# A change to a kernel

A Trainium2 kernel in raw Bass. Each change is traced through the code before it is run; then its result is given, and at the end why.

## The inputs

The reference program's inputs, by name, type and shape:

~~~text
x: float32 [8, 256, 128]
itok_B_0_2: int32 [8]
fside_Bx8_0: float32 [8, 8]
condB_sharedgateprob: float32 [8]
L0_cond_W1: float32 [128, 32]
L0_cond_b1: float32 [32]
L0_cond_v: float32 [32]
L0_ffn_ln1_g: float32 [128]
L0_ffn_ln1_b: float32 [128]
L0_ffn_w1: float32 [512, 128]
L0_ffn_b1: float32 [512]
L0_ffn_ln2_g: float32 [512]
L0_ffn_ln2_b: float32 [512]
L0_ffn_w2: float32 [128, 512]
L0_ffn_b2: float32 [128]
L1_cond_Wg: float32 [8, 128, 512]
L1_cond_Wu: float32 [8, 128, 512]
L1_cond_Wd: float32 [8, 512, 128]
L1_cond_Sg: float32 [128, 512]
L1_cond_Su: float32 [128, 512]
L1_cond_Sd: float32 [512, 128]
L1_ffn_w_gate: int32 [384, 128]
L1_ffn_w_up: int32 [384, 128]
L1_ffn_w_down: int32 [128, 384]
~~~

## The kernel

This version passes the check below. Parts that the changes do not touch are left out, as marked.

~~~python
from contextlib import ExitStack
import concourse.bass as bass
from concourse import mybir
F32 = mybir.dt.float32
F32R = mybir.dt.float32r
BF16 = mybir.dt.bfloat16
I32 = mybir.dt.int32
ALU = mybir.AluOpType
ACT = mybir.ActivationFunctionType
AX_X = mybir.AxisListType.X
P = 128
NEG = -1e30
LN_EPS = 1e-5
CLIP_EPS = 1e-5
QMAX = 127.0
ROUND = 12582912.0
XB_SLOT = 24
EXP_SLOT = 8
GELU_SLOT = 22
CENTRE_SLOT = (23, 23, 25, 27)
NORM_SLOT = (24, 26, 28, 30)
ROUND_SLOT = (25, 27, 29, 31)
TURN_SLOT = (28, 30, 32, 34)
TAKE_SLOT = (29, 31, 33, 35)
END = 39
FIRST_SLOTS = (*((n,) for n in range(33)), (33, 34), (35, 36), (37, 38))
FFN_AT = (5, 7, 8)
LOW_DVE = (0, 1, 2, 6, 8, 14, 15, 21, 22, 31, 32, 34, 37)
LAG = 6
LAST_LAG = 3
RING = 6
EXPERTS_BEFORE = 5
HIGH_PRE = {3: (0, 1, 2), 8: (3, 4, 5), 10: (6, 7, 8), 22: (9, 10, 11), 29: (12, 13, 14)}
LOW_PRE = {4: (0, 1, 2), 11: (3, 4, 5), 13: (6, 7, 8), 28: (9, 10, 11), 34: (12, 13, 14)}
SPLIT_FIRST = {5: (5, 0), 7: (5, 1), 9: (5, 2), 13: (6, 0), 15: (6, 1), 17: (6, 2), 19: (7, 0), 20: (7, 1),
               21: (7, 2), 24: (8, 0), 26: (8, 1), 28: (8, 2)}
def at_least(eng, sem, value):
    if isinstance(value, int) and value <= 0:
        return
    eng.wait_ge(sem, value)
def build(nc, x, itok, fside, sgate, c_w1, c_b1, c_v, ln1_g, ln1_b, w1, b1, ln2_g, ln2_b, w2, b2,
          Wg, Wu, Wd, Sg, Su, Sd, w_gate, w_up, w_down, out):
    B, S, D = x.shape
    A = c_w1.shape[1]
    H = w1.shape[0]
    E, _, F = Wg.shape
    H1 = w_gate.shape[0]
    NX = E + 1
    NB = 2
    TT = NB * S
    NBLK = TT // P
    LB = S // P
    NT = B * S // TT
    FC = F // P
    HC = H // P
    GC = H1 // P
    NE = NX * FC
    WC = 3 * F
    assert D == P and TT == 512 and F == 512 and H == 512
    EXPERTS = [("expert", c) for c in range(NE)]
    MIDDLE = list(EXPERTS)
    for c, at in enumerate(FFN_AT):
        MIDDLE.insert(at, ("ffn", c))
    FFN = [("ffn", c) for c in range(GC)]
    SEQ = [EXPERTS] + [MIDDLE] * (NT - 2) + [EXPERTS + FFN] + [FFN]
    BASE = [sum(len(q) for q in SEQ[:t]) for t in range(NT + 2)]
    CHUNKS = BASE[NT + 1]
    TILE_OF = [t for t in range(NT + 1) for _ in SEQ[t]]
    def group(g):
        t = TILE_OF[g]
        kind, c = SEQ[t][g - BASE[t]]
        return (t, c // FC) if kind == "expert" else (t - 1, "ffn")
    FIRST_OF, LAST_OF = {}, {}
# ... lines 74 to 76 left out
    BANK = {k: 1 if k == (NT - 2, "ffn") else 0 if k[1] == "ffn" else k[1] % 2 for k in FIRST_OF}
    TAKEN = {k: n + 1 for n, k in enumerate(sorted(LAST_OF, key=LAST_OF.get))}
    def bank_free(k):
        earlier = [q for q in FIRST_OF if BANK[q] == BANK[k] and FIRST_OF[q] < FIRST_OF[k]]
        return TAKEN[max(earlier, key=FIRST_OF.get)] if earlier else 0
    DUE = []
# ... lines 83 to 92 left out
    def by_dve(g):
        t = TILE_OF[g]
        return g - BASE[t] in (low_dve_first if t == 0 else LOW_DVE)
# ... lines 96 to 99 left out
    with ExitStack() as ctx:
        def sb(name, shape, dt=F32):
            return ctx.enter_context(nc.sbuf_tensor(name, shape, dt))
        def psum(name, shape, dt=F32):
            return ctx.enter_context(nc.psum_tensor(name, shape, dt))
        def sem(name):
            return ctx.enter_context(nc.semaphore(name))
        gate_ps = psum("gate_ps", [P, 2, TT])
        up_ps = psum("up_ps", [P, 2, TT])
        down_ps = psum("down_ps", [P, 2, TT])
        bank_a = psum("bank_a", [P, 512])
        bank_b = psum("bank_b", [P, 512])
        wx_hi = sb("wx_hi", [P, NX, WC], F32R)
        wx_lo = sb("wx_lo", [P, NX, WC], F32R)
        wf_hi = sb("wf_hi", [P, 3, H1], F32R)
        wf_lo = sb("wf_lo", [P, 3, H1], F32R)
        stage = sb("stage", [P, 2, WC])
        w1q = sb("w1q", [P, H], BF16)
        w2q = sb("w2q", [P, HC, D], BF16)
        cw1 = sb("cw1", [P, A])
# ... lines 120 to 122 left out
        g1_bc = sb("g1_bc", [P, D])
        be1_bc = sb("be1_bc", [P, D])
        b1_bc = sb("b1_bc", [P, H])
        g2_bc = sb("g2_bc", [P, H])
        be2_bc = sb("be2_bc", [P, H])
        b2_bc = sb("b2_bc", [P, D])
        itok_bc = sb("itok_bc", [P, B], I32)
        fs_bc = sb("fs_bc", [P, B, E])
        sg_bc = sb("sg_bc", [P, B])
        ident = sb("ident", [P, P])
        ident_bf = sb("ident_bf", [P, P], BF16)
        mask = sb("mask", [P, 3, LB, S], BF16)
        neg_sel = sb("neg_sel", [NB, NB, P], F32R)
        ones = sb("ones", [P, P])
        half = sb("half", [P, NBLK])
        magic = sb("magic", [P, 2])
        cnt_base = sb("cnt_base", [P, 3, LB])
# ... lines 140 to 145 left out
        absum = sb("absum", [P, 2])
        wdeq = sb("wdeq", [P, 2])
# ... lines 148 to 187 left out
        x1_all = sb("x1_all", [P, NT * NBLK, D])
        xT_hi = sb("xT_hi", [P, TT], F32R)
        xT_lo = sb("xT_lo", [P, TT], F32R)
        silu = sb("silu", [P, 3, TT])
        prod = silu
        h_hi = sb("h_hi", [P, RING, TT], F32R)
        h_lo = sb("h_lo", [P, RING, TT], F32R)
        acc = sb("acc", [P, TT])
        neg_f32 = acc[0:NB, 0:NB * P].rearrange("p (b q) -> p b q", b=NB)
        y_hi = sb("y_hi", [P, TT], F32R)
        y_lo = sb("y_lo", [P, TT], F32R)
        small_in = sem("small_in")
        first_in = sem("first_in")
        raw_in = [sem(f"raw_in{n}") for n in range(2)]
        const_ok = sem("const_ok")
        scal_ok = sem("scal_ok")
        wsum_ok = sem("wsum_ok")
        wmean_ok = sem("wmean_ok")
        wq_ok = sem("wq_ok")
        wqT_ok = sem("wqT_ok")
        wqT_read = sem("wqT_read")
        deq_ok = sem("deq_ok")
        wfT_ok = sem("wfT_ok")
        wfhi_ok = sem("wfhi_ok")
        wflo_ok = sem("wflo_ok")
        whi_ok = sem("whi_ok")
        wlo_ok = sem("wlo_ok")
        x_in = sem("x_in")
        itok_in = sem("itok_in")
        xaT_ok = sem("xaT_ok")
# ... lines 218 to 230 left out
        neg_ok = sem("neg_ok")
# ... lines 232 to 283 left out
        def low_done(g):
            mine = sum(by_dve(n) == by_dve(g) for n in range(g + 1))
            return (lo_dve_ok if by_dve(g) else lo_pool_ok), mine
        def slots_at(t, pos):
            return FIRST_SLOTS[pos] if t == 0 else (pos,)
        block = ctx.enter_context(nc.Block())
        def expert_dma(eng, e):
            st = stage[:, e % 2, :]
            wg_, wu_, wd_ = (Wg[e], Wu[e], Wd[e]) if e < E else (Sg, Su, Sd)
            eng.dma_start(st[:, 0:F], wg_).then_inc(raw_in[e % 2], 16)
            eng.dma_start(st[:, F:2 * F], wu_).then_inc(raw_in[e % 2], 16)
            eng.dma_start(st[:, 2 * F:].rearrange("p (c d) -> p c d", c=FC),
                          wd_.rearrange("(c p) d -> p c d", p=P)).then_inc(raw_in[e % 2], 16)
        def expert_split(eng, e, parts=3):
            eng.wait_ge(whi_ok, 3 * e + parts)
            eng.wait_ge(wlo_ok, 3 * e + parts)
        @block.sync
        def _(sp):
            def store_tile(t):
                sp.wait_ge(read_ok, TAKEN[t, "ffn"])
                rows = slice(t * NBLK, (t + 1) * NBLK)
                sp.dma_start(out_tiles[:, rows, :], x1_all[:, rows, :]).then_inc(stored, 16)
            def load_tile(t):
                sp.wait_ge(x1_ok, t)
                sp.wait_ge(bar_ok, t)
                sp.dma_start(xin[:, :, 0:D], x_tiles[:, t * NBLK:(t + 1) * NBLK, :]).then_inc(x_in, 16)
                sp.dma_start(itok_r[:, :], itok[t * NB:(t + 1) * NB].rearrange("(b o) -> b o", o=1))\
                    .then_inc(itok_in, 16)
            sp.dma_start(xin[:, :, 0:D], x_tiles[:, 0:NBLK, :]).then_inc(x_in, 16)
            sp.dma_start(stage[:, 0, 0:H].rearrange("p (c d) -> p c d", c=HC),
                         w1.rearrange("(c p) d -> p c d", p=P)).then_inc(raw_in[0], 16)
            sp.dma_start(stage[:, 0, H:2 * H], w2).then_inc(raw_in[0], 16)
            sp.dma_start(itok_r[:, :], itok[0:NB].rearrange("(b o) -> b o", o=1)).then_inc(itok_in, 16)
            sp.dma_start(itok_bc[:, :], itok.partition_broadcast(P)).then_inc(first_in, 16)
            for n, wsrc in enumerate((w_gate, w_up)):
                sp.dma_start(stage[:, 1, n * H1:(n + 1) * H1].bitcast(I32).rearrange("p (c d) -> p c d", c=GC),
                             wsrc.rearrange("(c p) d -> p c d", p=P)).then_inc(raw_in[1], 16)
            sp.dma_start(stage[:, 1, 2 * H1:3 * H1].bitcast(I32), w_down).then_inc(raw_in[1], 16)
            sp.dma_start(fs_bc[:, :, :], fside.partition_broadcast(P)).then_inc(small_in, 16)
            sp.dma_start(sg_bc[:, :], sgate.partition_broadcast(P)).then_inc(small_in, 16)
            for dst, src in ((g1_bc, ln1_g), (be1_bc, ln1_b), (b1_bc, b1), (g2_bc, ln2_g),
                             (be2_bc, ln2_b), (b2_bc, b2)):
                sp.dma_start(dst[:, :], src.partition_broadcast(P)).then_inc(small_in, 16)
            for e in range(NX):
                if e == 0:
                    sp.wait_ge(wq_ok, 2)
                elif e == 1:
                    sp.wait_ge(wfT_ok, 3)
                else:
                    expert_split(sp, e - 2)
                expert_dma(sp, e)
                if e == EXPERTS_BEFORE + 1:
                    load_tile(1)
            for t in range(1, NT - 1):
                load_tile(t + 1)
                store_tile(t - 1)
            store_tile(NT - 2)
            store_tile(NT - 1)
            sp.wait_ge(stored, 16 * NT)
        def raw_count(e):
            return 16 * ((2, 3)[e % 2] + 3 * (e // 2 + 1))
        @block.gpsimd
        def _(pool):
            pool.memset(half[:, :], -0.5).then_inc(const_ok, 1)
            pool.memset(magic[:, 0:1], ROUND)
            pool.memset(magic[:, 1:2], -ROUND)
# ... lines 350 to 373 left out
            pool.affine_select(out=mask[:, 1], in_=mask[:, 1], compare_op=ALU.is_ge, fill=NEG, base=0,
                               pattern=[[P, LB], [-1, S]], channel_multiplier=1).then_inc(const_ok, 1)
            pool.affine_select(out=mask[:, 2], in_=mask[:, 2], compare_op=ALU.not_equal, fill=NEG, base=0,
                               pattern=[[P, LB], [-1, S]], channel_multiplier=1).then_inc(const_ok, 1)
            pool.wait_ge(first_in, 16 * 4)
            for b in range(NB):
                pool.tensor_copy(vsel[:, b, b:b + 1], vcol[:, :]).then_inc(const_ok, 1)
            def split_low(e, part):
                cols = slice(part * F, (part + 1) * F)
                pool.wait_ge(whi_ok, 3 * e + part + 1)
                pool.tensor_tensor(wx_lo[:, e, cols], stage[:, e % 2, cols], wx_hi[:, e, cols].bitcast(F32),
                                   ALU.subtract).then_inc(wlo_ok, 1)
            def layer0(slot, t):
                if slot == 1:
                    at_least(pool, itok_in, 16 * t + 16)
                    at_least(pool, mrow_ok, t)
                    pool.tensor_copy(kind_r[:, 2:3], itok_r[:, :]).then_inc(bar_step, 1)
                    at_least(pool, bar_step, 5 * t + 1)
                    pool.tensor_scalar(kind_r[:, 0:1], kind_r[:, 2:3], 0.0, None, ALU.is_equal)\
                        .then_inc(bar_step, 1)
                    pool.tensor_scalar(kind_r[:, 1:2], kind_r[:, 2:3], 1.0, None, ALU.is_equal)\
                        .then_inc(bar_step, 1)
                    at_least(pool, bar_step, 5 * t + 3)
                    pool.tensor_scalar(bar_r[:, 0:2], kind_r[:, 0:2], 1.0, -NEG, ALU.subtract, ALU.mult)\
                        .then_inc(bar_step, 1)
                    pool.tensor_tensor(kind_r[:, 3:4], kind_r[:, 0:1], kind_r[:, 1:2], ALU.add)\
                        .then_inc(bar_step, 1)
                    at_least(pool, bar_step, 5 * t + 5)
                    pool.tensor_scalar(bar_r[:, 2:3], kind_r[:, 3:4], NEG, None, ALU.mult).then_inc(bar_ok, 1)
                    at_least(pool, scal_ok, 6)
                    at_least(pool, diff_ok, NB * t)
                if slot in (2, 3, 4):
                    for n in (2 * slot - 4, 2 * slot - 3):
                        b, k = n // 3, n % 3
                        ins = pool.tensor_scalar(kind_id[:, b, k, :], ident_bf[:, :], kind_all[:, k, t * NB + b:t * NB + b + 1],
                                                 None, ALU.mult)
                    ins.then_inc(kind_ok, 1)
                if slot == 11:
                    pool.wait_ge(v1_step, 3 * t + 3)
                    at_least(pool, ln1_ok, t)
                    pool.tensor_tensor(v1[:, 3, :], v1[:, 2, :], half[:, :], ALU.pow).then_inc(rstd1_ok, 1)
                    pool.wait_ge(rstd1_ok, t + 1)
                    pool.tensor_tensor(a1[:, :], v1[:, 3, :], rden[:, :], ALU.mult).then_inc(a1_ok, 1)
                if slot == XB_SLOT:
                    at_least(pool, pool_ok, NB * t + NB)
                    pool.tensor_tensor(xb, xb, b2_bc[:, :].unsqueeze(1).to_broadcast([P, NBLK, D]), ALU.add)\
                        .then_inc(xb_ok, 1)
                if slot == 13:
                    at_least(pool, am1_step, 3 * t + 3)
                    at_least(pool, z_ok, NBLK * t)
                    at_least(pool, wmean_ok, 2)
                    pool.tensor_scalar(rs1[:, :], am1[:, 1, :], wdeq[:, 0:1], None, ALU.mult).then_inc(rs1_ok, 1)
                if slot == 22:
                    pool.wait_ge(v2_ok, t + 1)
                    at_least(pool, ln2_ok, NBLK * t)
                    pool.tensor_tensor(a2[:, :], v2[:, :], half[:, :], ALU.pow).then_inc(a2_ok, 1)
                if slot == 34:
                    at_least(pool, am2_step, 12 * t + 12)
                    at_least(pool, x1_ok, t)
                    pool.tensor_scalar(rs2[:, :], am2[:, 1, :], wdeq[:, 1:2], None, ALU.mult).then_inc(rs2_ok, 1)
                if slot == 38:
                    at_least(pool, x1_ok, t + 1)
                    pool.tensor_copy(x1_all[:, t * NBLK:(t + 1) * NBLK, :], x1[:, :, :]).then_inc(x1kept, 1)
            def low(g):
                pool.wait_ge(hi_ok, g + 1)
                pool.tensor_tensor(h_lo[:, g % RING, :], prod[:, g % 3, :], h_hi[:, g % RING, :].bitcast(F32),
                                   ALU.subtract).then_inc(lo_pool_ok, 1)
            def tile(t, ahead):
                for pos in range(len(SEQ[t])):
                    g = BASE[t] + pos
                    if g >= 1 and not by_dve(g - 1):
                        low(g - 1)
                    if ahead is not None:
                        for slot in slots_at(t, pos):
                            layer0(slot, ahead)
                    if t == 0 and pos in SPLIT_FIRST:
                        split_low(*SPLIT_FIRST[pos])
            for slot in range(END):
                if slot == XB_SLOT:
                    pool.wait_ge(small_in, 16 * 8)
                layer0(slot, 0)
                for n in LOW_PRE.get(slot, ()):
                    split_low(n // 3, n % 3)
            for t in range(NT):
                tile(t, t + 1 if t + 1 < NT else None)
            for g in range(BASE[NT] - 1, CHUNKS):
# ... lines 460 to 462 left out
        def _(act):
            def split_high(e, part):
                cols = slice(part * F, (part + 1) * F)
                if part == 0:
                    act.wait_ge(raw_in[e % 2], raw_count(e))
                act.activation(wx_hi[:, e, cols], stage[:, e % 2, cols], ACT.Copy).then_inc(whi_ok, 1)
            def layer0(slot, t):
                if slot == 1:
                    act.wait_ge(xaT_ok, t + 1)
                    act.activation(xT[:, :], bank_a[:, :], ACT.Copy).then_inc(xT_ok, 1)
                if slot == 3:
                    act.wait_ge(attn_ok, t + 1)
                    act.activation(tanhT[:, :], bank_b[0:A, :], ACT.Tanh, bias=cb1[:, 0:1]).then_inc(tanh_ok, 1)
                if slot == 8:
                    act.wait_ge(scol_ok, t + 1)
                    for b in range(NB):
                        bank = (bank_a, bank_b)[b]
                        act.wait_ge(diff_ok, NB * t + b + 1)
                        for l in range(LB):
                            ins = act.activation(pT[:, b, l, :], bank[:, l * S:(l + 1) * S], ACT.Exp,
                                                 bias=scol[:, b * LB + l:b * LB + l + 1])
                        ins.then_inc(p_ok, 1)
                if slot == 14:
                    act.wait_ge(am1_step, 3 * t + 3)
                    for j in range(NBLK):
                        ins = act.activation(lnx[:, j, :], lnx[:, j, :], ACT.Identity, bias=magic[:, 0:1],
                                             scale=am1[:, 2, j:j + 1])
                    ins.then_inc(q1f_ok, 1)
                    act.wait_ge(q1f_ok, t + 1)
                    at_least(act, q2ps_ok, NBLK * t)
                    act.activation(q1[:, :, :], lnx[:, :, :], ACT.Identity, bias=magic[:, 1:2]).then_inc(q1_ok, 1)
                if slot == 16:
                    act.wait_ge(q1ps_ok, t + 1)
                    act.activation(q1T[:, :], bank_a[:, 0:TT // 2].bitcast(BF16), ACT.Copy).then_inc(q1T_ok, 1)
                if slot == GELU_SLOT:
                    for j in range(NBLK):
                        act.wait_ge(z_ok, NBLK * t + j + 1)
                        act.activation(hid[:, j, :], hid[:, j, :], ACT.Gelu).then_inc(gelu_ok, 1)
                for j in range(NBLK):
                    if slot == ROUND_SLOT[j]:
                        act.wait_ge(am2_step, 12 * t + 3 * j + 3)
                        act.activation(hid[:, j, :], hid[:, j, :], ACT.Identity, bias=magic[:, 0:1],
                                       scale=am2[:, 2, j:j + 1]).then_inc(q2f_ok, 1)
                        act.wait_ge(q2f_ok, NBLK * t + j + 1)
                        at_least(act, q2ps_ok, NBLK * (t - 1) + j + 1)
                        act.activation(q2[:, j, :], hid[:, j, :], ACT.Identity, bias=magic[:, 1:2])\
                            .then_inc(q2_ok, 1)
                    if slot == TAKE_SLOT[j]:
                        act.wait_ge(q2ps_ok, NBLK * t + j + 1)
                        act.activation(q2T[:, j, :], (bank_a, bank_b)[j % 2][:, 0:TT // 2].bitcast(BF16),
                                       ACT.Copy).then_inc(q2T_ok, 1)
                if slot == END:
                    act.wait_ge(x1T_ps, t + 1)
                    at_least(act, up_ok, BASE[t])
                    act.activation(xT_hi[:, :], bank_b[:, :], ACT.Copy).then_inc(xhi_ok, 1)
            def high(g):
                act.wait_ge(prod_ok, g + 1)
                at_least(act, down_ok, g - RING + 1)
                act.activation(h_hi[:, g % RING, :], prod[:, g % 3, :], ACT.Copy).then_inc(hi_ok, 1)
# ... lines 522 to 526 left out
            def mixture_high(t):
                act.wait_ge(read_ok, TAKEN[t, NX - 1])
                act.wait_ge(up_ok, BASE[t + 1])
                act.activation(y_hi[:, :], acc[:, :], ACT.Copy).then_inc(yhi_ok, 1)
            def tile(t, ahead):
                for pos in range(len(SEQ[t])):
                    g = BASE[t] + pos
                    if pos >= 1:
                        high(g - 1)
                    if ahead is not None and pos == GELU_SLOT:
                        layer0(pos, ahead)
                    gate_silu(g)
                    if t > 0 and pos == 2:
                        mixture_high(t - 1)
                    if ahead is not None and pos != GELU_SLOT:
                        for slot in slots_at(t, pos):
                            layer0(slot, ahead)
                    if t == 0 and pos in SPLIT_FIRST:
                        split_high(*SPLIT_FIRST[pos])
                if ahead is not None:
                    layer0(END, ahead)
                high(BASE[t + 1] - 1)
            act.dma_start(cw1[:, :], c_w1).then_inc(first_in, 16)
            act.dma_start(cb1[:, :], c_b1.rearrange("(a o) -> a o", o=1)).then_inc(first_in, 16)
            act.dma_start(vcol[:, :], c_v.rearrange("(a o) -> a o", o=1)).then_inc(first_in, 16)
            act.wait_ge(const_ok, 1)
            act.activation(warm[:, :], half[:, 0:1], ACT.Exp)
            for slot in range(END + 1):
                if slot == 3:
                    act.wait_ge(const_ok, 9)
                    act.activation(neg_sel[:, :, :], neg_f32, ACT.Copy).then_inc(neg_ok, 1)
                    act.wait_ge(first_in, 16 * 4)
                layer0(slot, 0)
                if slot == 10:
                    act.wait_ge(wfT_ok, 3)
                    for n in range(3):
                        ins = act.activation(wf_hi[:, n, :], (gate_ps[:, 0], gate_ps[:, 1], up_ps[:, 0])[n][:, 0:H1],
                                             ACT.Copy)
                    ins.then_inc(wfhi_ok, 1)
                for n in HIGH_PRE.get(slot, ()):
                    split_high(n // 3, n % 3)
            for t in range(NT):
                tile(t, t + 1 if t + 1 < NT else None)
            mixture_high(NT - 1)
# ... lines 571 to 573 left out
        @block.vector
        def _(dve):
            def kinds():
                dve.wait_ge(first_in, 16 * 4)
                dve.tensor_copy(itok_f[:, :], itok_bc[:, :]).then_inc(scal_ok, 2)
                dve.wait_ge(scal_ok, 2)
                for k in range(2):
                    dve.tensor_scalar(kind_all[:, k, :], itok_f[:, :], float(k), None, ALU.is_equal)\
                        .then_inc(scal_ok, 1)
                dve.wait_ge(scal_ok, 4)
                dve.tensor_scalar(kind_all[:, 2, :], kind_all[:, 0, :], -1.0, 1.0, ALU.mult, ALU.add)\
                    .then_inc(scal_ok, 1)
                dve.wait_ge(scal_ok, 5)
                dve.tensor_tensor(kind_all[:, 2, :], kind_all[:, 2, :], kind_all[:, 1, :], ALU.subtract)\
                    .then_inc(scal_ok, 1)
            def counts():
                dve.wait_ge(const_ok, 21)
                dve.wait_ge(scal_ok, 6)
                dve.tensor_tensor(cnt_all[:, :, :], kind_all[:, 0, :].unsqueeze(2).to_broadcast([P, B, LB]),
                                  cnt_base[:, 0, :].unsqueeze(1).to_broadcast([P, B, LB]), ALU.mult)\
                    .then_inc(scal_ok, 1)
                for k in (1, 2):
                    dve.wait_ge(scal_ok, 5 + 2 * k)
                    dve.tensor_tensor(cnt_tmp[:, :, :], kind_all[:, k, :].unsqueeze(2).to_broadcast([P, B, LB]),
                                      cnt_base[:, k, :].unsqueeze(1).to_broadcast([P, B, LB]), ALU.mult)\
                        .then_inc(scal_ok, 1)
                    dve.wait_ge(scal_ok, 6 + 2 * k)
                    dve.tensor_tensor(cnt_all[:, :, :], cnt_all[:, :, :], cnt_tmp[:, :, :], ALU.add)\
                        .then_inc(scal_ok, 1)
            def mixture_scalars():
                dve.wait_ge(small_in, 16 * 8)
                dve.tensor_scalar(one_m_sg[:, :], sg_bc[:, :], -1.0, 1.0, ALU.mult, ALU.add).then_inc(scal_ok, 1)
                dve.tensor_copy(coef_all[:, :, E], sg_bc[:, :]).then_inc(scal_ok, 1)
                dve.wait_ge(scal_ok, 13)
                dve.tensor_tensor(coef_all[:, :, 0:E], fs_bc[:, :, :],
                                  one_m_sg[:, :].unsqueeze(2).to_broadcast([P, B, E]), ALU.mult)\
                    .then_inc(scal_ok, 1)
                dve.wait_ge(scal_ok, 14)
            def sum_weights():
                dve.wait_ge(raw_in[0], 32)
                for n in range(2):
                    ins = dve.tensor_reduce(absum[:, n:n + 1], stage[:, 0, n * H:(n + 1) * H], AX_X, ALU.add,
                                            apply_absolute_value=True)
                ins.then_inc(wsum_ok, 1)
            def quantise_weights():
                dve.wait_ge(wsum_ok, 2)
                dve.tensor_scalar(wdeq[:, :], down_ps[:, 0, 0:2], 1.0 / (H * D), CLIP_EPS, ALU.mult, ALU.max)\
                    .then_inc(wmean_ok, 1)
                dve.wait_ge(wmean_ok, 1)
                dve.reciprocal(wscale[:, :], wdeq[:, :]).then_inc(wmean_ok, 1)
                dve.wait_ge(wmean_ok, 2)
                raw = stage[:, 0, 0:2 * H].rearrange("p (n h) -> p n h", n=2)
                for n in range(2):
                    dve.tensor_scalar(raw[:, n, :], raw[:, n, :], wscale[:, n:n + 1], 1.0, ALU.mult, ALU.min)\
                        .then_inc(wmean_ok, 1)
                for n in range(2):
                    dve.wait_ge(wmean_ok, 3 + n)
                    dve.tensor_scalar(raw[:, n, :], raw[:, n, :], -1.0, ROUND, ALU.max, ALU.add)\
                        .then_inc(wmean_ok, 1)
                for n in range(2):
                    dve.wait_ge(wmean_ok, 5 + n)
                    dve.tensor_scalar(q2[:, n, :], raw[:, n, :], ROUND, None, ALU.subtract).then_inc(wq_ok, 1)
            def transposed_quantised():
                dve.wait_ge(wqT_ok, 1)
                dve.tensor_copy(w1q[:, :], down_ps[:, 0, 0:H // 2].bitcast(BF16)).then_inc(wqT_read, 1)
                dve.wait_ge(wqT_ok, 2)
                dve.tensor_copy(w2q[:, :, :], down_ps[:, 1, 0:H // 2].bitcast(BF16)
                                .rearrange("p (c d) -> p c d", c=HC)).then_inc(wqT_read, 1)
            def dequantise_ffn1():
                dve.wait_ge(raw_in[1], 48)
                dve.tensor_scalar(stage[:, 1, 0:3 * H1], stage[:, 1, 0:3 * H1].bitcast(I32), 1.0 / 127.0, None,
                                  ALU.mult).then_inc(deq_ok, 1)
            def ffn1_low():
                dve.wait_ge(wfhi_ok, 1)
                for n in range(3):
                    ins = dve.tensor_tensor(wf_lo[:, n, :], (gate_ps[:, 0], gate_ps[:, 1], up_ps[:, 0])[n][:, 0:H1],
                                            wf_hi[:, n, :].bitcast(F32), ALU.subtract)
                ins.then_inc(wflo_ok, 1)
            def layer0(slot, t):
                if slot == 4:
# ... lines 654 to 681 left out
                pooled = [(bank_a, bank_b)[j // LB][:, (j % LB) * (D + 1):(j % LB + 1) * (D + 1)]
                          for j in range(NBLK)]
                if slot == 10:
                    dve.wait_ge(pool_ok, NB * t + NB)
                    for b in range(NB):
                        ins = dve.tensor_tensor(
                            den[:, b * LB:(b + 1) * LB].unsqueeze(2),
# ... lines 689 to 696 left out
                if slot == 11:
# ... lines 698 to 706 left out
                    dve.wait_ge(v1_step, 3 * t + 2)
                    dve.tensor_scalar(v1[:, 2, :], v1[:, 1, :], LN_EPS, None, ALU.add).then_inc(v1_step, 1)
                    at_least(dve, x1kept, t)
                    at_least(dve, xhi_ok, t)
                    for j in range(NBLK):
                        ins = dve.scalar_tensor_tensor(out=lnx[:, j, :], in0=pooled[j][:, 0:D], scalar=mv[:, j, 0:1],
                                                       in1=g1_bc[:, :], op0=ALU.subtract, op1=ALU.mult)
                    ins.then_inc(ln1_mid, 1)
# ... lines 715 to 789 left out
            def low(g):
                dve.wait_ge(hi_ok, g + 1)
                dve.tensor_tensor(h_lo[:, g % RING, :], prod[:, g % 3, :], h_hi[:, g % RING, :].bitcast(F32),
                                  ALU.subtract).then_inc(lo_dve_ok, 1)
# ... lines 794 to 813 left out
            def mixture_low(t):
                dve.wait_ge(yhi_ok, t + 1)
                dve.tensor_tensor(y_lo[:, :], acc[:, :], y_hi[:, :].bitcast(F32), ALU.subtract).then_inc(ylo_ok, 1)
# ... lines 817 to 826 left out
            def tile(t, ahead):
                for pos in range(len(SEQ[t])):
                    g = BASE[t] + pos
                    if g >= 2:
                        take(DUE[g - 2], DUE[g - 1])
                    if g >= 1 and by_dve(g - 1):
                        low(g - 1)
                    if ahead is not None and pos == GELU_SLOT:
                        layer0(pos, ahead)
                    multiply(g)
                    if t > 0 and pos == 3:
                        mixture_low(t - 1)
                    if ahead is not None and pos != GELU_SLOT:
                        for slot in slots_at(t, pos):
                            layer0(slot, ahead)
                if ahead is not None:
                    layer0(END, ahead)
            for slot in range(END + 1):
                if slot == 0:
                    sum_weights()
                    kinds()
                    quantise_weights()
                    counts()
                    dequantise_ffn1()
                layer0(slot, 0)
                if slot == 6:
                    transposed_quantised()
                    mixture_scalars()
                if slot == 14:
                    ffn1_low()
            for t in range(NT):
                tile(t, t + 1 if t + 1 < NT else None)
# ... lines 859 to 867 left out
        def _(pe):
            def mean_weights():
                pe.wait_ge(wsum_ok, 1)
                pe.matmul(down_ps[:, 0, 0:2], ones[:, :], absum[:, :], start=True, stop=True).then_inc(wsum_ok, 1)
            def transpose_ffn0():
                pe.wait_ge(wq_ok, 2)
                for n in range(2):
                    bank = down_ps[:, n, 0:H // 2].bitcast(BF16)
                    for c in range(HC):
                        ins = pe.transpose(bank[:, c * P:(c + 1) * P], q2[:, n, c * P:(c + 1) * P], ident_bf[:, :])
                    ins.then_inc(wqT_ok, 1)
            def transpose_ffn1():
                pe.wait_ge(deq_ok, 1)
                for n in range(3):
                    bank = (gate_ps[:, 0], gate_ps[:, 1], up_ps[:, 0])[n]
                    for c in range(GC):
                        ins = pe.transpose(bank[:, c * P:(c + 1) * P],
                                           stage[:, 1, n * H1 + c * P:n * H1 + (c + 1) * P], ident[:, :])
                    ins.then_inc(wfT_ok, 1)
            def layer0(slot, t):
                if slot == 0:
                    pe.wait_ge(x_in, 16 * t + 16)
                    for j in range(NBLK):
# ... lines 891 to 1016 left out
            def downs(first, last):
                for g in range(first, last + 1):
                    down(g)
            def tile(t, ahead):
                for pos in range(len(SEQ[t])):
                    g = BASE[t] + pos
                    since = DUE[g - 1] if g else -1
                    if t > 0 and pos == 0:
                        downs(since + 1, g - 3)
                        since = g - 3
                    gate_up(g)
                    downs(since + 1, DUE[g])
                    if ahead is not None:
                        for slot in slots_at(t, pos):
                            layer0(slot, ahead)
            pe.wait_ge(const_ok, 9)
            for slot in range(END):
                if slot == 2:
                    pe.wait_ge(first_in, 16 * 4)
                if slot == 3:
                    pe.wait_ge(const_ok, 21)
                if slot == 8:
                    pe.wait_ge(neg_ok, 1)
                layer0(slot, 0)
                if slot == 2:
                    mean_weights()
                if slot == 3:
                    transpose_ffn0()
                    transpose_ffn1()
            pe.wait_ge(wflo_ok, 1)
            pe.wait_ge(wqT_read, 2)
            for t in range(NT):
                tile(t, t + 1 if t + 1 < NT else None)
            downs(DUE[-1] + 1, BASE[NT] - 1)
# ... lines 1051 to 1053 left out
_INS = ["x", "itok_B_0_2", "fside_Bx8_0", "condB_sharedgateprob", "L0_cond_W1", "L0_cond_b1", "L0_cond_v",
# ... lines 1055 to 1057 left out
def kernel(**inputs):
# ... lines 1059 to 1063 left out
    for name in _INS:
        a = np.ascontiguousarray(inputs[name])
        arrays[f"in_{name}"] = a
        args.append(nc.dram_tensor(f"in_{name}", a.shape, mybir.dt.from_np(a.dtype), kind="ExternalInput").ap())
    out = nc.dram_tensor("out_0", arrays["in_x"].shape, F32, kind="ExternalOutput").ap()
# ... lines 1069 to 1072 left out
~~~

## The check

Each version is built for the chip and then run in the instruction-level simulator with its race detector on. The run must end, and the outputs must be finite and agree with the reference within bounds. A version can fail by a data race, a semaphore race, a deadlock, NaN or inf, wrong values, a read of memory that it has not written, or a refusal by the build. The simulator fills memory that was never written with NaN and refuses most reads of bytes that still belong to an earlier tile.

## Change 1, to the kernel above

~~~diff
--- before.py
+++ after.py
@@ -29,10 +29,11 @@
 LAG = 6
 LAST_LAG = 3
 RING = 6
-EXPERTS_BEFORE = 5
-HIGH_PRE = {3: (0, 1, 2), 8: (3, 4, 5), 10: (6, 7, 8), 22: (9, 10, 11), 29: (12, 13, 14)}
-LOW_PRE = {4: (0, 1, 2), 11: (3, 4, 5), 13: (6, 7, 8), 28: (9, 10, 11), 34: (12, 13, 14)}
-SPLIT_FIRST = {5: (5, 0), 7: (5, 1), 9: (5, 2), 13: (6, 0), 15: (6, 1), 17: (6, 2), 19: (7, 0), 20: (7, 1),
+EXPERTS_BEFORE = 4
+HIGH_PRE = {3: (0, 1, 2, 3, 4), 8: (5, 6, 7, 8), 22: (9, 10), 31: (11,)}
+LOW_PE = {3: (0, 1, 2), 9: (3, 4, 5, 6, 7, 8), 19: (9, 10), 30: (11,)}
+LOW_TAKE = {3: (0, 1), 7: (2,), 8: (3, 4, 5, 6), 21: (7, 8), 29: (9,), 33: (10,), 35: (11,)}
+SPLIT_FIRST = {0: (4, 0), 1: (4, 1), 3: (4, 2), 5: (5, 0), 7: (5, 1), 9: (5, 2), 13: (6, 0), 15: (6, 1), 17: (6, 2), 19: (7, 0), 20: (7, 1),
                21: (7, 2), 24: (8, 0), 26: (8, 1), 28: (8, 2)}
 def at_least(eng, sem, value):
     if isinstance(value, int) and value <= 0:
@@ -133,6 +134,7 @@
         ident_bf = sb("ident_bf", [P, P], BF16)
         mask = sb("mask", [P, 3, LB, S], BF16)
         neg_sel = sb("neg_sel", [NB, NB, P], F32R)
+        neg_ident = sb("neg_ident", [P, P], F32R)
         ones = sb("ones", [P, P])
         half = sb("half", [P, NBLK])
         magic = sb("magic", [P, 2])
@@ -188,7 +190,9 @@
         x1_all = sb("x1_all", [P, NT * NBLK, D])
         xT_hi = sb("xT_hi", [P, TT], F32R)
         xT_lo = sb("xT_lo", [P, TT], F32R)
+        w12 = x1_all[:, NBLK:3 * NBLK, :].rearrange("p (n c) d -> p n (c d)", n=2)
         silu = sb("silu", [P, 3, TT])
+        wf_raw = silu[:, :, 0:H1]
         prod = silu
         h_hi = sb("h_hi", [P, RING, TT], F32R)
         h_lo = sb("h_lo", [P, RING, TT], F32R)
@@ -197,6 +201,9 @@
         y_hi = sb("y_hi", [P, TT], F32R)
         y_lo = sb("y_lo", [P, TT], F32R)
         small_in = sem("small_in")
+        cw_in = sem("cw_in")
+        w12_in = sem("w12_in")
+        wf_in = sem("wf_in")
         first_in = sem("first_in")
         raw_in = [sem(f"raw_in{n}") for n in range(2)]
         const_ok = sem("const_ok")
@@ -211,6 +218,7 @@
         wfhi_ok = sem("wfhi_ok")
         wflo_ok = sem("wflo_ok")
         whi_ok = sem("whi_ok")
+        wlo_ps = sem("wlo_ps")
         wlo_ok = sem("wlo_ok")
         x_in = sem("x_in")
         itok_in = sem("itok_in")
@@ -286,6 +294,9 @@
             return (lo_dve_ok if by_dve(g) else lo_pool_ok), mine
         def slots_at(t, pos):
             return FIRST_SLOTS[pos] if t == 0 else (pos,)
+        def low_bank(n):
+            return (gate_ps[:, 0, :], gate_ps[:, 1, :], up_ps[:, 0, :])[n % 3]
+        ffn1_ps = (up_ps[:, 1, 0:H1], down_ps[:, 0, 0:H1], down_ps[:, 1, 0:H1])
         block = ctx.enter_context(nc.Block())
         def expert_dma(eng, e):
             st = stage[:, e % 2, :]
@@ -310,27 +321,25 @@
                 sp.dma_start(itok_r[:, :], itok[t * NB:(t + 1) * NB].rearrange("(b o) -> b o", o=1))\
                     .then_inc(itok_in, 16)
             sp.dma_start(xin[:, :, 0:D], x_tiles[:, 0:NBLK, :]).then_inc(x_in, 16)
-            sp.dma_start(stage[:, 0, 0:H].rearrange("p (c d) -> p c d", c=HC),
-                         w1.rearrange("(c p) d -> p c d", p=P)).then_inc(raw_in[0], 16)
-            sp.dma_start(stage[:, 0, H:2 * H], w2).then_inc(raw_in[0], 16)
+            sp.dma_start(itok_bc[:, :], itok.partition_broadcast(P)).then_inc(first_in, 16)
             sp.dma_start(itok_r[:, :], itok[0:NB].rearrange("(b o) -> b o", o=1)).then_inc(itok_in, 16)
-            sp.dma_start(itok_bc[:, :], itok.partition_broadcast(P)).then_inc(first_in, 16)
+            sp.dma_start(w12[:, 0, :].rearrange("p (c d) -> p c d", c=HC),
+                         w1.rearrange("(c p) d -> p c d", p=P)).then_inc(w12_in, 16)
+            sp.dma_start(w12[:, 1, :], w2).then_inc(w12_in, 16)
+            for e in range(2):
+                expert_dma(sp, e)
             for n, wsrc in enumerate((w_gate, w_up)):
-                sp.dma_start(stage[:, 1, n * H1:(n + 1) * H1].bitcast(I32).rearrange("p (c d) -> p c d", c=GC),
-                             wsrc.rearrange("(c p) d -> p c d", p=P)).then_inc(raw_in[1], 16)
-            sp.dma_start(stage[:, 1, 2 * H1:3 * H1].bitcast(I32), w_down).then_inc(raw_in[1], 16)
+                sp.dma_start(wf_raw[:, n, :].bitcast(I32).rearrange("p (c d) -> p c d", c=GC),
+                             wsrc.rearrange("(c p) d -> p c d", p=P)).then_inc(wf_in, 16)
+            sp.dma_start(wf_raw[:, 2, :].bitcast(I32), w_down).then_inc(wf_in, 16)
+            for dst, src in ((g1_bc, ln1_g), (be1_bc, ln1_b), (b1_bc, b1), (b2_bc, b2)):
+                sp.dma_start(dst[:, :], src.partition_broadcast(P)).then_inc(small_in, 16)
             sp.dma_start(fs_bc[:, :, :], fside.partition_broadcast(P)).then_inc(small_in, 16)
             sp.dma_start(sg_bc[:, :], sgate.partition_broadcast(P)).then_inc(small_in, 16)
-            for dst, src in ((g1_bc, ln1_g), (be1_bc, ln1_b), (b1_bc, b1), (g2_bc, ln2_g),
-                             (be2_bc, ln2_b), (b2_bc, b2)):
+            for dst, src in ((g2_bc, ln2_g), (be2_bc, ln2_b)):
                 sp.dma_start(dst[:, :], src.partition_broadcast(P)).then_inc(small_in, 16)
-            for e in range(NX):
-                if e == 0:
-                    sp.wait_ge(wq_ok, 2)
-                elif e == 1:
-                    sp.wait_ge(wfT_ok, 3)
-                else:
-                    expert_split(sp, e - 2)
+            for e in range(2, NX):
+                expert_split(sp, e - 2)
                 expert_dma(sp, e)
                 if e == EXPERTS_BEFORE + 1:
                     load_tile(1)
@@ -341,7 +350,7 @@
             store_tile(NT - 1)
             sp.wait_ge(stored, 16 * NT)
         def raw_count(e):
-            return 16 * ((2, 3)[e % 2] + 3 * (e // 2 + 1))
+            return 48 * (e // 2 + 1)
         @block.gpsimd
         def _(pool):
             pool.memset(half[:, :], -0.5).then_inc(const_ok, 1)
@@ -375,7 +384,7 @@
                                pattern=[[P, LB], [-1, S]], channel_multiplier=1).then_inc(const_ok, 1)
             pool.affine_select(out=mask[:, 2], in_=mask[:, 2], compare_op=ALU.not_equal, fill=NEG, base=0,
                                pattern=[[P, LB], [-1, S]], channel_multiplier=1).then_inc(const_ok, 1)
-            pool.wait_ge(first_in, 16 * 4)
+            pool.wait_ge(first_in, 16 * 3)
             for b in range(NB):
                 pool.tensor_copy(vsel[:, b, b:b + 1], vcol[:, :]).then_inc(const_ok, 1)
             def split_low(e, part):
@@ -414,7 +423,7 @@
                     pool.tensor_tensor(v1[:, 3, :], v1[:, 2, :], half[:, :], ALU.pow).then_inc(rstd1_ok, 1)
                     pool.wait_ge(rstd1_ok, t + 1)
                     pool.tensor_tensor(a1[:, :], v1[:, 3, :], rden[:, :], ALU.mult).then_inc(a1_ok, 1)
-                if slot == XB_SLOT:
+                if slot == (13 if t == 0 else XB_SLOT):
                     at_least(pool, pool_ok, NB * t + NB)
                     pool.tensor_tensor(xb, xb, b2_bc[:, :].unsqueeze(1).to_broadcast([P, NBLK, D]), ALU.add)\
                         .then_inc(xb_ok, 1)
@@ -449,11 +458,9 @@
                     if t == 0 and pos in SPLIT_FIRST:
                         split_low(*SPLIT_FIRST[pos])
             for slot in range(END):
-                if slot == XB_SLOT:
+                if slot == 13:
                     pool.wait_ge(small_in, 16 * 8)
                 layer0(slot, 0)
-                for n in LOW_PRE.get(slot, ()):
-                    split_low(n // 3, n % 3)
             for t in range(NT):
                 tile(t, t + 1 if t + 1 < NT else None)
             for g in range(BASE[NT] - 1, CHUNKS):
@@ -466,6 +473,10 @@
                 if part == 0:
                     act.wait_ge(raw_in[e % 2], raw_count(e))
                 act.activation(wx_hi[:, e, cols], stage[:, e % 2, cols], ACT.Copy).then_inc(whi_ok, 1)
+            def low_take(n):
+                act.wait_ge(wlo_ps, n + 1)
+                act.activation(wx_lo[:, n // 3, (n % 3) * F:(n % 3 + 1) * F], low_bank(n), ACT.Copy)\
+                    .then_inc(wlo_ok, 1)
             def layer0(slot, t):
                 if slot == 1:
                     act.wait_ge(xaT_ok, t + 1)
@@ -546,25 +557,30 @@
                 if ahead is not None:
                     layer0(END, ahead)
                 high(BASE[t + 1] - 1)
-            act.dma_start(cw1[:, :], c_w1).then_inc(first_in, 16)
+            act.dma_start(cw1[:, :], c_w1).then_inc(cw_in, 16)
             act.dma_start(cb1[:, :], c_b1.rearrange("(a o) -> a o", o=1)).then_inc(first_in, 16)
             act.dma_start(vcol[:, :], c_v.rearrange("(a o) -> a o", o=1)).then_inc(first_in, 16)
             act.wait_ge(const_ok, 1)
             act.activation(warm[:, :], half[:, 0:1], ACT.Exp)
+            act.wait_ge(const_ok, 9)
+            act.activation(neg_sel[:, :, :], neg_f32, ACT.Copy).then_inc(neg_ok, 1)
+            act.activation(neg_ident[:, :], ident[:, :], ACT.Copy, scale=-1.0).then_inc(neg_ok, 1)
             for slot in range(END + 1):
                 if slot == 3:
-                    act.wait_ge(const_ok, 9)
-                    act.activation(neg_sel[:, :, :], neg_f32, ACT.Copy).then_inc(neg_ok, 1)
-                    act.wait_ge(first_in, 16 * 4)
+                    act.wait_ge(first_in, 16 * 3)
                 layer0(slot, 0)
-                if slot == 10:
+                for n in HIGH_PRE.get(slot, ()) if slot != 3 else HIGH_PRE[3][:3]:
+                    split_high(n // 3, n % 3)
+                if slot == 22:
                     act.wait_ge(wfT_ok, 3)
                     for n in range(3):
-                        ins = act.activation(wf_hi[:, n, :], (gate_ps[:, 0], gate_ps[:, 1], up_ps[:, 0])[n][:, 0:H1],
-                                             ACT.Copy)
+                        ins = act.activation(wf_hi[:, n, :], ffn1_ps[n], ACT.Copy)
                     ins.then_inc(wfhi_ok, 1)
-                for n in HIGH_PRE.get(slot, ()):
-                    split_high(n // 3, n % 3)
+                for n in LOW_TAKE.get(slot, ()):
+                    low_take(n)
+                if slot == 3:
+                    for n in HIGH_PRE[3][3:]:
+                        split_high(n // 3, n % 3)
             for t in range(NT):
                 tile(t, t + 1 if t + 1 < NT else None)
             mixture_high(NT - 1)
@@ -574,7 +590,7 @@
         @block.vector
         def _(dve):
             def kinds():
-                dve.wait_ge(first_in, 16 * 4)
+                dve.wait_ge(first_in, 16 * 3)
                 dve.tensor_copy(itok_f[:, :], itok_bc[:, :]).then_inc(scal_ok, 2)
                 dve.wait_ge(scal_ok, 2)
                 for k in range(2):
@@ -610,19 +626,19 @@
                     .then_inc(scal_ok, 1)
                 dve.wait_ge(scal_ok, 14)
             def sum_weights():
-                dve.wait_ge(raw_in[0], 32)
+                dve.wait_ge(w12_in, 32)
                 for n in range(2):
-                    ins = dve.tensor_reduce(absum[:, n:n + 1], stage[:, 0, n * H:(n + 1) * H], AX_X, ALU.add,
+                    ins = dve.tensor_reduce(absum[:, n:n + 1], w12[:, n, :], AX_X, ALU.add,
                                             apply_absolute_value=True)
                 ins.then_inc(wsum_ok, 1)
             def quantise_weights():
                 dve.wait_ge(wsum_ok, 2)
-                dve.tensor_scalar(wdeq[:, :], down_ps[:, 0, 0:2], 1.0 / (H * D), CLIP_EPS, ALU.mult, ALU.max)\
+                dve.tensor_scalar(wdeq[:, :], down_ps[:, 1, 0:2], 1.0 / (H * D), CLIP_EPS, ALU.mult, ALU.max)\
                     .then_inc(wmean_ok, 1)
                 dve.wait_ge(wmean_ok, 1)
                 dve.reciprocal(wscale[:, :], wdeq[:, :]).then_inc(wmean_ok, 1)
                 dve.wait_ge(wmean_ok, 2)
-                raw = stage[:, 0, 0:2 * H].rearrange("p (n h) -> p n h", n=2)
+                raw = w12
                 for n in range(2):
                     dve.tensor_scalar(raw[:, n, :], raw[:, n, :], wscale[:, n:n + 1], 1.0, ALU.mult, ALU.min)\
                         .then_inc(wmean_ok, 1)
@@ -634,20 +650,17 @@
                     dve.wait_ge(wmean_ok, 5 + n)
                     dve.tensor_scalar(q2[:, n, :], raw[:, n, :], ROUND, None, ALU.subtract).then_inc(wq_ok, 1)
             def transposed_quantised():
-                dve.wait_ge(wqT_ok, 1)
-                dve.tensor_copy(w1q[:, :], down_ps[:, 0, 0:H // 2].bitcast(BF16)).then_inc(wqT_read, 1)
                 dve.wait_ge(wqT_ok, 2)
-                dve.tensor_copy(w2q[:, :, :], down_ps[:, 1, 0:H // 2].bitcast(BF16)
-                                .rearrange("p (c d) -> p c d", c=HC)).then_inc(wqT_read, 1)
+                for n, dst in enumerate((w1q[:, :], w2q[:, :, :].rearrange("p c d -> p (c d)"))):
+                    ins = dve.tensor_copy(dst, down_ps[:, 0, :].bitcast(BF16)[:, n * H:(n + 1) * H])
+                ins.then_inc(wqT_read, 2)
             def dequantise_ffn1():
-                dve.wait_ge(raw_in[1], 48)
-                dve.tensor_scalar(stage[:, 1, 0:3 * H1], stage[:, 1, 0:3 * H1].bitcast(I32), 1.0 / 127.0, None,
-                                  ALU.mult).then_inc(deq_ok, 1)
+                dve.wait_ge(wf_in, 48)
+                dve.tensor_scalar(wf_raw, wf_raw.bitcast(I32), 1.0 / 127.0, None, ALU.mult).then_inc(deq_ok, 1)
             def ffn1_low():
                 dve.wait_ge(wfhi_ok, 1)
                 for n in range(3):
-                    ins = dve.tensor_tensor(wf_lo[:, n, :], (gate_ps[:, 0], gate_ps[:, 1], up_ps[:, 0])[n][:, 0:H1],
-                                            wf_hi[:, n, :].bitcast(F32), ALU.subtract)
+                    ins = dve.tensor_tensor(wf_lo[:, n, :], ffn1_ps[n], wf_hi[:, n, :].bitcast(F32), ALU.subtract)
                 ins.then_inc(wflo_ok, 1)
             def layer0(slot, t):
                 if slot == 4:
@@ -682,6 +695,7 @@
                 pooled = [(bank_a, bank_b)[j // LB][:, (j % LB) * (D + 1):(j % LB + 1) * (D + 1)]
                           for j in range(NBLK)]
                 if slot == 10:
+                    dve.wait_ge(scal_ok, 11)
                     dve.wait_ge(pool_ok, NB * t + NB)
                     for b in range(NB):
                         ins = dve.tensor_tensor(
@@ -843,16 +857,17 @@
                     layer0(END, ahead)
             for slot in range(END + 1):
                 if slot == 0:
+                    kinds()
                     sum_weights()
-                    kinds()
+                layer0(slot, 0)
+                if slot == 6:
                     quantise_weights()
                     counts()
+                if slot == 13:
+                    transposed_quantised()
                     dequantise_ffn1()
-                layer0(slot, 0)
-                if slot == 6:
-                    transposed_quantised()
                     mixture_scalars()
-                if slot == 14:
+                if slot == NORM_SLOT[-1]:
                     ffn1_low()
             for t in range(NT):
                 tile(t, t + 1 if t + 1 < NT else None)
@@ -868,22 +883,30 @@
         def _(pe):
             def mean_weights():
                 pe.wait_ge(wsum_ok, 1)
-                pe.matmul(down_ps[:, 0, 0:2], ones[:, :], absum[:, :], start=True, stop=True).then_inc(wsum_ok, 1)
+                pe.matmul(down_ps[:, 1, 0:2], ones[:, :], absum[:, :], start=True, stop=True).then_inc(wsum_ok, 1)
             def transpose_ffn0():
                 pe.wait_ge(wq_ok, 2)
                 for n in range(2):
-                    bank = down_ps[:, n, 0:H // 2].bitcast(BF16)
+                    bank = down_ps[:, 0, :].bitcast(BF16)[:, n * H:(n + 1) * H]
                     for c in range(HC):
                         ins = pe.transpose(bank[:, c * P:(c + 1) * P], q2[:, n, c * P:(c + 1) * P], ident_bf[:, :])
                     ins.then_inc(wqT_ok, 1)
             def transpose_ffn1():
                 pe.wait_ge(deq_ok, 1)
                 for n in range(3):
-                    bank = (gate_ps[:, 0], gate_ps[:, 1], up_ps[:, 0])[n]
                     for c in range(GC):
-                        ins = pe.transpose(bank[:, c * P:(c + 1) * P],
-                                           stage[:, 1, n * H1 + c * P:n * H1 + (c + 1) * P], ident[:, :])
+                        ins = pe.transpose(ffn1_ps[n][:, c * P:(c + 1) * P], wf_raw[:, n, c * P:(c + 1) * P],
+                                           ident[:, :])
                     ins.then_inc(wfT_ok, 1)
+            def split_low(n):
+                e, cols = n // 3, slice((n % 3) * F, (n % 3 + 1) * F)
+                if n % 3 == 0:
+                    pe.wait_ge(raw_in[e % 2], raw_count(e))
+                at_least(pe, wlo_ok, n - 2)
+                pe.matmul(low_bank(n), ident[:, :], stage[:, e % 2, cols], start=True, stop=False)
+                pe.wait_ge(whi_ok, n + 1)
+                pe.matmul(low_bank(n), neg_ident[:, :], wx_hi[:, e, cols], start=False, stop=True)\
+                    .then_inc(wlo_ps, 1)
             def layer0(slot, t):
                 if slot == 0:
                     pe.wait_ge(x_in, 16 * t + 16)
@@ -1032,19 +1055,23 @@
             pe.wait_ge(const_ok, 9)
             for slot in range(END):
                 if slot == 2:
-                    pe.wait_ge(first_in, 16 * 4)
+                    pe.wait_ge(cw_in, 16)
                 if slot == 3:
+                    mean_weights()
                     pe.wait_ge(const_ok, 21)
-                if slot == 8:
-                    pe.wait_ge(neg_ok, 1)
+                    pe.wait_ge(first_in, 16 * 3)
+                    pe.wait_ge(neg_ok, 2)
+                if slot == 17:
+                    pe.wait_ge(wqT_read, 2)
                 layer0(slot, 0)
-                if slot == 2:
-                    mean_weights()
-                if slot == 3:
+                if slot == 9:
                     transpose_ffn0()
+                if slot == 19:
                     transpose_ffn1()
+                for n in LOW_PE.get(slot, ()):
+                    split_low(n)
             pe.wait_ge(wflo_ok, 1)
-            pe.wait_ge(wqT_read, 2)
+            pe.wait_ge(wlo_ok, 3 * EXPERTS_BEFORE)
             for t in range(NT):
                 tile(t, t + 1 if t + 1 < NT else None)
             downs(DUE[-1] + 1, BASE[NT] - 1)
~~~

### Trace

1. Hunks in diff order.
- Constants: `EXPERTS_BEFORE` 5→4. New `HIGH_PRE`, `LOW_PE`, `LOW_TAKE`; `LOW_PRE` goes; `SPLIT_FIRST` gains expert 4.
- Memory: new `neg_ident` (512 B per partition); views `w12` in `x1_all`, `wf_raw` in `silu`.
- Semaphores `cw_in`, `w12_in`, `wf_in`, `wlo_ps`; bank helpers `low_bank`, `ffn1_ps`.
- SP: loads reordered, experts 0 and 1 loaded at once, `small_in` loads in a new order; `raw_count` is `48 * (e // 2 + 1)`.
- Pool: `first_in` 48, xb at slot 13 for t=0, no prologue split_low.
- ACT: `low_take`, earlier `neg_sel`, `neg_ident`, wf_hi at slot 22.
- DVE: `quantise_weights` and `counts` after slot 6; `transposed_quantised`, `dequantise_ffn1`, `mixture_scalars` after slot 13; `ffn1_low` after slot 30; a `scal_ok` wait at slot 10.
- PE: mean in down_ps bank 1, ffn0 transposes packed in down_ps bank 0, new `split_low`, moved waits.

2. Semaphore totals. `first_in` gets itok_bc, cb1, vcol: 48, and every printed wait is now `16 * 3`. cw1 moved to `cw_in`, waited by PE at slot 2. `small_in` gets 4+2+2 = 8 loads, 128, matching `16 * 8`. `w12_in` reaches 32, `wf_in` 48. `raw_in[0]` reaches 48 for expert 0, 96 for expert 2, 144 for expert 4, as `raw_count` gives. These close.

3. Views. NBLK = 4, so `w12` covers 8 rows of 128 = 2×512 floats. Its contents are finished at `wq_ok`; Pool writes tile 1 of `x1_all` only after `x1_ok` reaches 2. GC = 3, so H1 = 384 and `wf_raw` fits inside 512-wide silu rows. PE reads it at slot 19, before any gate product exists for ACT. Dequantise keeps 4-byte elements in place.

4. Does the split pipeline deadlock? ACT slot 3 makes highs 0,1,2, takes 0,1, highs 3,4. PE slot 3 issues n=0,1,2, needing `whi_ok` 1,2,3. ACT slot 7 takes 2, so `wlo_ok` is 3 and SP loads expert 2. ACT slot 8 makes highs 5 to 8 (raw_in[0] ≥ 96), then takes 3 to 6. PE slot 9: n=5 needs `wlo_ok` 3, n=6 needs 4, n=8 needs 6; the takes follow `wlo_ps` 4 to 7 in turn. No cycle.

5. Later trips: PE slot 19 n=9 needs `wlo_ok` 7 (take 6) and `whi_ok` 10, which ACT gives at slot 22 after GELU. The PE part that feeds z is left out, so whether it ends by slot 19 is not decided here. `transpose_ffn1` precedes n=9, so `wfT_ok` 3 is available. n=11 at PE slot 30 needs `whi_ok` 12, from ACT slot 31; ACT's TAKE_SLOT[1]=31 needs the PE turn of slot 30, issued before n=11. Take 11 at slot 35 gives `wlo_ok` 12. No printed cycle.

6. Can `wlo_ok` be met by mixed increments? Pool's first increment (expert 4 part 0) waits `whi_ok` 13. ACT emits that in tile 0 after take 11, and the Trainium skill page on PSUM states that the ScalarE queue is strict FIFO. So 12 precedes 13. `expert_split(2)` asks 9/9 before expert 4 overwrites stage 0, and `wlo_ok` 9 implies `wlo_ps` 9, hence PE's reads are done.

7. `load_tile(1)` now follows expert 5. It waits `x1_ok` 1 and `bar_ok` 1, both prologue products. Expert 6 needs 15/15 from tile 0 positions 0, 1, 3. Fine.

8. PSUM. low_bank uses gate 0, gate 1, up 0; ffn1 uses up 1, down 0, down 1. The packed ffn0 transposes are 1024 bf16 = 2 KiB, one bank. DVE reads them after `wqT_ok` 2; PE rewrites down 0 at slot 19, past its `wqT_read` 2 wait at slot 17. The mean in down 1 is read before `wq_ok`. PE's final waits on `wflo_ok` and `wlo_ok` 12 cover the tile start. Row reuse in low_bank: n waits `wlo_ok` n−2, i.e. take n−3. Closed.

9. Arithmetic: ident×stage starts the group, neg_ident×wx_hi adds with start=False. Operand pairs are F32/F32 and F32R/F32R; each bank holds one open group. `neg_ident` is ordered by `neg_ok` 2, and `neg_sel` too. The result is raw minus high.

10. DVE reorder. `cnt_all` at slot 10: counts runs after slot 6 and ends at `scal_ok` 11 (6, 7, 8, 9, 10, 11), matching the new wait. mixture's 13 and 14 follow. q2 is read by PE at slot 9, and DVE's slot 13 wait on `wqT_ok` precedes the `am2_step` increments that ACT's q2 write at slot 25 waits for.

11. What waits went with the moved blocks? Before, `mixture_scalars()` ran after slot 6 and began with `dve.wait_ge(small_in, 16 * 8)`. Now it runs `if slot == 13`, after `layer0(slot, 0)`. DVE slot 11 has `scalar_tensor_tensor(... in1=g1_bc[:, :] ...)`. g1_bc is written by an SP load that signals `small_in`. Does another wait cover it?
- The printed slot 11 waits are `v1_step` (statistics), `x1kept` and `xhi_ok`, both 0 at t=0.
- Slot 10 waits `scal_ok` 11 and `pool_ok`, neither derived from `small_in`.
- Pool's own wait on `small_in` is now at slot 13, after its slot 11, so nothing from Pool carries it.
- SP signals that DVE consumed are `first_in` and `w12_in`. Sharing SP's queue with those loads does not order the g1_bc load before DVE's read: the Trainium skill's DMA page says only the full completion count shows that data landed.

12. Part of DVE slot 11 (nine lines) is left out; they are unchanged. In the printed code the only DVE wait on `small_in` was the one at slot 6, and it has moved past the reader. The g1_bc load now sits behind both experts' loads and the wf loads, so it may also land late. b1_bc is needed later, after slot 13; g2_bc and be2_bc also. Only the slot 11 to 12 readers (g1_bc, likely be1_bc) lose their guard.

13. Weighing: the unordered pair is the DMA write of g1_bc against the DVE read at slot 11 of tile 0. It is a missing ordering on every schedule; if the load is late the bytes would be unwritten NaN, but the race detector likely has the pair. The unseen z placement against slot 19 is a lesser risk of deadlock. The forecast is a data race on the layer-norm constants.

Verdict before the run: it fails with a data race (chance of passing: 27 in 100).

### Result

The version failed with a data race.

~~~text
RaceCondition: Single-core race (core 0)
READ(g1_bc) without proper synchronization with prior op WRITE(g1_bc) that updates small_in to 16, but this READ only waited on small_in >= 0. The prior op is SDMA packets on HWDGE queue of SP (qSPDynamicHW) engines 0,1,2,3,4,5,6,7,8,9,10,11,12,13,14,15 (#14 on engine 0).
Prior Instruction I-66 :  SP DMACopy out=[dt.float32@g1_bc_set:[[128, 128], [1, 128]]] in=[dt.float32@in_L0_ffn_ln1_g_set:[[0, 128], [1, 128]]] queue=qSPDynamicHW mode=Copy oob_is_err=True cce_op=AluOpType.bypass single_packet=False ant_dge_precooked=True  update:S[small_in]+=16
Current Instruction I-1879 : DVE TensorScalarPtr out=[dt.float32@lnx_set:[[512, 128], [1, 128]]] in=[dt.float32@bank_a_set:[[512, 128], [1, 128]], dt.float32@mv_set:[[8, 128], [1, 1]], dt.float32@g1_bc_set:[[128, 128], [1, 128]]] op0=AluOpType.subtract reverse0=False op1=AluOpType.mult reverse1=False apply_transpose=False is_tensor_scalar_addr=False is_scalar_tensor_tensor=True is_tensor_tensor_scan=False negate_second_output=False 
~~~

## Trying a fix

Steps 11 and 12 of the trace already found this fault. I-66 is SP's `g1_bc` load, raising `small_in` to 16; I-1879 is DVE's slot 11 `scalar_tensor_tensor`, whose queue had waited only for 0. DVE needs the full 128 after slot 6, where the old wait stood.

~~~diff
--- before.py
+++ after.py
@@ -864,4 +864,5 @@
                     quantise_weights()
                     counts()
+                    dve.wait_ge(small_in, 16 * 8)
                 if slot == 13:
                     transposed_quantised()
~~~

All eight `small_in` loads total 128, so the wait cannot pass before `g1_bc` and the other broadcasts have landed, and it precedes every later DVE slot. SP issues them before its first `expert_split`, behind no semaphore wait, so no cycle arises. No count changes. What remains is a second fault that the early stop hid: the left-out z work against PE's `whi_ok` 10 wait at slot 19, or left-out DVE reads at slot 4 that leaned on `const_ok` 21. Chance of passing: 83 in 100.

The patched version passed the check.

The run confirms that the added wait removes the race and that no other fault the check can see was behind it; the patched version was not run on a chip. The patch cures the fault but adds more order than needed: DVE slots 7 to 10 now wait for all eight loads, as they did before the change, though in the printed code the first DVE reader of such a load is in slot 11. A wait just before that reader would order it as well; whether the left-out lines of slots 7 to 10 read one of these buffers cannot be seen. `mixture_scalars()` keeps its own wait, now redundant.

## Why change 1 failed

The deciding rule is in the Trainium skill's DMA page: only the full completion count shows that data has landed. Before the change, the wait that opened `mixture_scalars()` after slot 6 protected every later DVE reader of the broadcast constants. Nothing printed in the failing version orders this read on a chip either, so stale scale values are possible there (not run).

The trace in hindsight. The forecast was right, by the real cause. Step 11 decided it: it followed the moved wait past the slot 11 reader and ruled out each substitute. Recounted and holding: `first_in` 48, `scal_ok` 11 after `counts`, PE n=9 needing `wlo_ok` 7, and expert 6 needing 15/15.

Steps 5, 11 and 12 rested partly on left-out layer0 lines. Naming `be1_bc` as a second unguarded reader was a guess; the added wait covers it too, but no message names it. The patched version settles the doubt over a deadlock at slot 19, since it keeps that pipeline and the run ended.

To carry over. When a helper that begins with a semaphore wait is moved later on an engine, list every reader between its old and new place that relied on that wait, including readers of other buffers counted on the same semaphore and readers on other engines that were ordered through it. Where an SP load fills the buffer, as here, each needs a wait of its own or another chain of waits that covers it.
